# A change to a kernel

A Trainium2 kernel in raw Bass. Each change is traced through the code before it is run; then its result is given, and at the end why.

## The inputs

From the reference program:

~~~python
kernel_name = 'mk_xattn_ffn_d4_seqx_r8_d59ff1'
~~~

The reference program's inputs, by name, type and shape:

~~~text
x: float32 [4, 256, 128]
ctx_1024: float32 [4, 64, 128]
fside_SxS2_0: float32 [256, 64]
mask_BxS_bf1: bool [4, 256]
L0_xattn_Wq: float32 [128, 128]
L0_xattn_Wk: float32 [128, 128]
L0_xattn_Wv: float32 [128, 128]
L0_xattn_Wo: float32 [128, 128]
L0_ffn_Wr: float32 [128, 8]
L0_ffn_W1: float32 [8, 128, 512]
L0_ffn_W2: float32 [8, 512, 128]
L1_xattn_fm_w: float32 [8, 8]
L1_xattn_fm_b: float32 [8]
L1_xattn_fc_w: float32 [128, 256]
L1_xattn_fc_b: float32 [128]
L1_ffn_gate_w: float32 [16, 128]
L1_ffn_Wg: float32 [16, 512, 128]
L1_ffn_Wu: float32 [16, 512, 128]
L1_ffn_Wd: float32 [16, 128, 512]
L1_ffn_Sg: float32 [256, 128]
L1_ffn_Su: float32 [256, 128]
L1_ffn_Sd: float32 [128, 256]
L2_xattn_W_q: float32 [128, 128]
L2_xattn_W_k: float32 [128, 128]
L2_xattn_W_v: float32 [128, 128]
L2_xattn_W_o: float32 [128, 128]
L2_ffn_Wr: float32 [128, 16]
L2_ffn_Wg: float32 [16, 128, 64]
L2_ffn_Wu: float32 [16, 128, 64]
L2_ffn_Wd: float32 [16, 64, 128]
L2_ffn_Sg: float32 [128, 128]
L2_ffn_Su: float32 [128, 128]
L2_ffn_Sd: float32 [128, 128]
L3_xattn_Wq: float32 [16, 128, 64]
L3_xattn_Wk: float32 [16, 128, 64]
L3_xattn_Wv: float32 [16, 128, 64]
L3_xattn_Wo: float32 [1024, 128]
L3_ffn_router_w: float32 [8, 128]
L3_ffn_gate_w: float32 [8, 352, 128]
L3_ffn_up_w: float32 [8, 352, 128]
L3_ffn_down_w: float32 [8, 128, 352]
~~~

## The kernel

This version passes the check below. Parts that the changes do not touch are left out, as marked.

~~~python
import math
from contextlib import ExitStack
import concourse.bass as bass
from concourse import mybir
ALU = mybir.AluOpType
ACT = mybir.ActivationFunctionType
AX = mybir.AxisListType
F32 = mybir.dt.float32
BF16 = mybir.dt.bfloat16
I32 = mybir.dt.int32
U8 = mybir.dt.uint8
P = 128
D = 128
TOK = 1024
T = TOK // P
B = 4
# ... lines 17 to 20 left out
HALF = TOK // 2
# ... lines 22 to 32 left out
F3_UNIT = 2 * F3_I + 3 * 128
BLOCKS = 15
WMAX = 3 * 512
def build(nc, x_in, ctxT, fside, qmask, aw0, aw1, fmT, fmb, fcb, aw2, aw3,
          wr0, wr1, wr2, wr3, fw0, fw1, fw2, fw3, sh1, sh2, out):
    with ExitStack() as ctx:
        def sb(name, shape, dt=F32):
            return ctx.enter_context(nc.sbuf_tensor(name, shape, dt))
        sems = {}
        def S(name):
            if name not in sems:
                sems[name] = ctx.enter_context(nc.semaphore(name.replace(" ", "_")))
            return sems[name]
        bank = [ctx.enter_context(nc.psum_tensor(f"bank{i}", [P, 512], F32)) for i in range(8)]
# ... lines 47 to 53 left out
        neghalf = sb("neghalf", [P, T])
# ... lines 55 to 60 left out
        chan_i = sb("chan_i", [P, 1], I32)
        sgn_i = sb("sgn_i", [P, 1], I32)
        sgn = sb("sgn", [P, 1])
        mod16 = sb("mod16", [P, 1])
# ... lines 65 to 71 stand in the diff
        qm8 = sb("qm8", [P, T], U8)
        qm = sb("qm", [P, T])
        aw0_sb = sb("aw0_sb", [P, 4, D])
        aw1_sb = sb("aw1_sb", [P, 2, D])
# ... lines 76 to 79 left out
        w3 = wbig[:, 0:8 * F3_UNIT]
        fmrep = sb("fmrep", [P, 9])
# ... lines 82 to 88 stand in the diff
        kblk = sb("kblk", [P, 2, TOK])
# ... lines 90 to 96 left out
        PT = sb("PT", [P, 2, 2, 512])
# ... lines 98 to 102 left out
        table_try = sb("table_try", [P, 1])
# ... lines 104 to 106 left out
        xb2 = wring[:, 2, 1024:1536].rearrange("p (j k d) -> p j k d", j=2, k=2)
        xbT2 = wring[:, 3, 1024:1536].rearrange("p (j q) -> p j q", j=2)
        qT2 = PT[:, 0, 0, :].rearrange("p (j q) -> p j q", j=2)
        rd2 = PT[:, 0, 1, :].rearrange("p (j q) -> p j q", j=2)
        ob2 = PT[:, 1, 0, :].rearrange("p (j q) -> p j q", j=2)
# ... lines 112 to 118 left out
        rd1 = PT[:, 0, 0, :].rearrange("p (c q) -> p c q", c=2)
        ob1 = PT[:, 0, 1, :].rearrange("p (c q) -> p c q", c=2), PT[:, 1, 0, :].rearrange("p (c q) -> p c q", c=2)
# ... lines 121 to 124 left out
        ones1 = sb("ones1", [P, 2, 16])
# ... lines 126 to 149 left out
        sg = sb("sg", [P, 2, 512])
        hh = PT[:, :, :, :].rearrange("p a b n -> p (a b) n")
# ... lines 152 to 157 left out
        xgr = sb("xgr", [P, 4, D + 16])
# ... lines 159 to 168 stand in the diff
        small = [v.rearrange("p (t e c) -> p t e c", t=T, e=e) for v, e in ((kblk_bf[:, 1, 0:T * 8 * 16], 8), (lg_bf[:, 0, 0:T * P], 16))]
        large = [v.rearrange("p (t e c) -> p t e c", t=T, e=e) for v, e in ((kblk_bf[:, 0, 0:T * 8 * 24], 8), (kblk_bf[:, 0, :], 16))]
        b_num = lg_bf[:, 1, :].rearrange("p (t s k e c) -> p t s k e c", t=T, s=2, k=2, e=4)
        a_num = [v.rearrange("p (t e c) -> p t e c", t=T, e=16) for v in (kblk_bf[:, 1, 0:T * P], lg_bf[:, 1, 0:T * P])]
# ... lines 173 to 175 left out
        idx = sb("idx", [P, 16], I32)
        second = sb("second", [P, T * 8])
        tile_of = sb("tile_of", [P, T * 8])
# ... lines 179 to 183 left out
        spread0 = sb("spread0", [96, 2, 8, 16])
# ... lines 185 to 191 stand in the diff
            return xgr0[rows, b, cols] if b < 15 else xgr0_last[rows, b - 15, cols]
# ... lines 193 to 195 left out
        ysum = lg[:, :, :, :].rearrange("p j h k -> p (j h k)").rearrange("p (c t d) -> p c t d", c=2, t=T)
# ... lines 197 to 201 left out
        rowd = nc.dram_tensor("rows1", (TOK, D + 16), F32, kind="Internal").ap()
        rowd0 = nc.dram_tensor("rows0", (TOK, D + 8), F32, kind="Internal").ap()
        yd = nc.dram_tensor("choices0", (2 * TOK, D), F32, kind="Internal").ap()
        xd = nc.dram_tensor("residual1", (TOK, D), F32, kind="Internal").ap()
        xd_odd = nc.dram_tensor("residual1_odd", (TOK, D), F32, kind="Internal").ap()
        rowd3 = nc.dram_tensor("rows3", (TOK, 2 * D), F32, kind="Internal").ap()
# ... lines 208 to 218 left out
        num3 = kblk_bf[:, 1, 0:T * 2 * BLOCKS].rearrange("p (t k b) -> p t k b", t=T, k=2)
# ... lines 220 to 225 left out
        eoff = sb("eoff", [P, BLOCKS], I32)
# ... lines 227 to 229 left out
        pos = sb("pos", [P, T], I32)
# ... lines 231 to 252 left out
        def _(sp):
            x_t = x_in.rearrange("(t p) d -> p t d", p=P)
            sp.dma_start(x[:, 0:4, :], x_t[:, 0:4, :]).then_inc(S("x_in"), 16)
# ... lines 256 to 260 left out
                sp.dma_start(wr_sb[i][:, :], w).then_inc(S("wr_in"), 16)
# ... lines 262 to 268 stand in the diff
            sp.dma_start(sh2_sb[:, :, :], sh2).then_inc(S("sh_in"), 16)
# ... lines 270 to 276 left out
            sp.dma_start(yd.rearrange("(p b) d -> p b d", p=P), rowpad[:, :].unsqueeze(1).broadcast_to([P, 2 * T, D])
                         ).then_inc(S("padded"), 16)
            sp.dma_start(xd_odd.rearrange("(p b) d -> p b d", p=P), rowpad[:, :].unsqueeze(1).broadcast_to([P, T, D])
# ... lines 280 to 286 stand in the diff
            sp.dma_start(rowd0_t[:, :, D:D + 8], rq[:, 0:NP[0]].rearrange("p (t e) -> p t e", t=T)).then_inc(S("rows_in"), 16)
# ... lines 288 to 292 left out
                load_weights(1, u, u)
# ... lines 294 to 303 stand in the diff
            sp.dma_start(rowd_t[:, :, D:D + 16], rq[:, :].rearrange("p (t e) -> p t e", t=T)).then_inc(S("rows_in"), 16)
            sp.wait_ge(S("x_shared"), 2)
            sp.dma_start(xd_t, x[:, :, :]).then_inc(S("x_stored"), 16)
# ... lines 307 to 311 left out
            for u in range(2):
# ... lines 313 to 319 stand in the diff
                sp.dma_start(ysum[:, 0, half, :], xd_odd_t[:, half, :]).then_inc(S(landed), 16)
            sp.wait_ge(S("attn_done"), 3)
            for e in range(5, 8):
                sp.dma_start(w3[:, e * F3_UNIT:(e + 1) * F3_UNIT], fw3[e]).then_inc(S("w3_in"), 16)
            for u in range(2, 8):
                sp.wait_ge(S("down2"), done_value(2, u - 2))
                load_weights(2, u, u % 2)
# ... lines 327 to 333 stand in the diff
            sp.dma_start(rowd3_t[:, :, 0:D], xn[:, :, :]).then_inc(S("rows_in"), 16)
            sp.wait_ge(S("out_done"), 16 * BLOCKS)
        @block.gpsimd
        def _(pool):
            step = [0]
            def chain(ins):
                ins.then_inc(S("pool_step"), 1)
                step[0] += 1
                pool.wait_ge(S("pool_step"), step[0])
            chain(pool.memset(neghalf[:, :], -0.5))
            chain(pool.memset(ident[:, :], 0.0))
            chain(pool.affine_select(out=ident[:, :], in_=ident[:, :], compare_op=ALU.not_equal, fill=1.0,
                                     base=0, pattern=[[-1, P]], channel_multiplier=1))
            chain(pool.memset(hm8[:, :], 1.0))
            chain(pool.affine_select(out=hm8[:, :], in_=hm8[:, :], compare_op=ALU.is_ge, fill=0.0,
                                     base=0, pattern=[[-8, 16]], channel_multiplier=1))
            pool.affine_select(out=hm8[:, :], in_=hm8[:, :], compare_op=ALU.is_ge, fill=0.0,
                               base=7, pattern=[[8, 16]], channel_multiplier=-1).then_inc(S("const"), 1)
            pool.wait_ge(S("const"), 1)
            def later_constants():
                pool.memset(rowpad[:, :], 0.0).then_inc(S("rowpad"), 1)
# ... lines 355 to 369 stand in the diff
                                         base=0, pattern=[[1, P]], channel_multiplier=-1))
                chain(pool.memset(mx1[:, :, :, :], 0.0))
                chain(pool.memset(ones1[:, :, :], 0.0))
# ... lines 373 to 453 left out
            for layer in range(4):
# ... lines 455 to 462 left out
                elif layer in attn_layers:
# ... lines 464 to 469 stand in the diff
                            pool.tensor_tensor(out=pr[:, j], in0=pr[:, j],
# ... lines 471 to 499 left out
        def _(pe):
# ... lines 501 to 592 left out
            def attention(layer):
# ... lines 594 to 648 left out
                for t in range(-2, T + 1):
# ... lines 650 to 665 left out
# ... lines 666 to 672 stand in the diff
                pe.wait_ge(S("less"), 1)
                def query(b):
                    if b:
                        pe.wait_ge(S("mxT1"), b)
                    for k in range(2):
                        pe.wait_ge(S("xb2"), 2 * b + k + 1)
# ... lines 679 to 702 left out
                def scores(b):
                    pe.wait_ge(S("mxT1"), b + 1)
                    for r in range(2):
# ... lines 706 to 712 left out
                        for i in range(4):
                            rows = slice(32 * i, 32 * i + 32)
                            mm = pe.matmul(bank[i][:, r * 256:(r + 1) * 256], less[rows, r].rearrange("p s k -> p (s k)"),
# ... lines 716 to 729 stand in the diff
# ... lines 730 to 736 left out
                def project(b):
                    pe.wait_ge(S("ob2"), b + 1)
# ... lines 739 to 746 stand in the diff
                features(0)
                keep_busy(4, 6)
                row_scores(0, 0)
                keep_busy(3, 6)
# ... lines 751 to 754 left out
                for b in range(-1, B):
                    if b + 2 < B:
                        query(b + 2)
                    if b + 1 < B:
# ... lines 759 to 769 stand in the diff
# ... lines 770 to 773 left out
            def attention2():
                pe.wait_ge(S("wqT"), 1)
                keys3()
                def turn(b):
                    if b >= 1:
                        pe.wait_ge(S("xbT2"), 4 + b)
                    for k in range(2):
                        pe.wait_ge(S("xb2"), 8 + 2 * b + k + 1)
                        mm = pe.transpose(bank[4][:, k * P:(k + 1) * P], xb2[:, b % 2, k, :], ident[:, :])
                    mm.then_inc(S("xT2_mm"), 1)
# ... lines 784 to 800 left out
                def sums(b):
                    pe.wait_ge(S("clip2"), 2 * b + 2)
                    if b >= 1:
                        pe.wait_ge(S("res2"), 8 + 2 * b)
                    for r in range(2):
                        for j in range(4):
                            mm = pe.matmul(bank[7][32 * j:32 * j + 32, 0:256], ones2[:, r, :], pe2[b % 2][:, j, r * 256:(r + 1) * 256],
                                           start=(r == 0), stop=(r == 1), skip_group_check=True)
                    mm.then_inc(S("o2_mm"), 1)
# ... lines 810 to 817 left out
                def project(b):
                    pe.wait_ge(S("ob2"), 4 + b + 1)
                    for k in range(2):
# ... lines 821 to 831 stand in the diff
                turn(1)
# ... lines 833 to 836 left out
                for b in range(B):
                    if b + 1 < B:
                        scores(b + 1)
                    if b + 2 < B:
                        turn(b + 2)
                    if b == 0:
                        keep_half(6)
                    sums(b)
# ... lines 845 to 850 stand in the diff
# ... lines 851 to 884 left out
            def keep_busy(n, free):
                for _ in range(n):
                    pe.matmul(bank[free][:, :], zero_bf[:, 0:P], zero_bf[:, :], start=True, stop=True)
# ... lines 888 to 927 left out
                def down(s):
                    e, m = divmod(s, 4)
                    pe.wait_ge(S("x_h"), s + 1)
                    if m == 0 and e >= 2:
                        pe.wait_ge(S("yT0"), e - 1)
                    pe.matmul(bank[6 + e % 2][:, 0:CAP[0]], wring[:, e % 4, 512 + m * P:512 + (m + 1) * P], hh[:, s % 4, 0:CAP[0]],
                              start=(m == 0), stop=(m == 3)).then_inc(S("x_down"), 1)
# ... lines 935 to 959 left out
                def up(q, wg, wu, u):
                    r, cols = q % 2, slice((q % 2) * 512, (q % 2 + 1) * 512)
                    pe.wait_ge(S("h2"), q + (CREDIT - 1))
                    pe.matmul(bank[2 * r][:, :], wg, xnT[:, cols], start=True, stop=True)
                    if u is not None:
                        pe.matmul(bank[4 + r][:, :], pair_of[:, u, :, :].rearrange("p s m -> p (s m)"), gT3[:, cols],
                                  start=True, stop=True)
                    pe.matmul(bank[2 * r + 1][:, :], wu, xnT[:, cols], start=True, stop=True).then_inc(S("gu2"), 1)
                def down(q, wd):
                    pe.wait_ge(S("h2"), q + (CREDIT + 1))
                    pe.matmul(bank[6 + q % 2][:, :], wd, hh[:, q % 2, :], start=False, stop=False,
                              skip_group_check=True).then_inc(S("down2"), 1)
# ... lines 972 to 1004 left out
            def experts3():
# ... lines 1006 to 1011 left out
                for t in range(T):
                    if t % 4 == 0:
                        pe.wait_ge(S("num_t"), 2 + t // 4 + 1)
                    mm = pe.matmul(bank[4][:, 0:2 * BLOCKS], in_block[:, t, :], num3[:, t].rearrange("p k b -> p (k b)"),
                                   start=(t == 0), stop=(t == T - 1))
# ... lines 1017 to 1023 stand in the diff
# ... lines 1024 to 1029 left out
                def up(b):
                    pe.wait_ge(S("x_Tc"), 24 + b + 1)
                    if b >= 2:
                        pe.wait_ge(S("x_sg"), 16 + b - 1)
                    pe.matmul(bank[2 + b % 2][:, 0:F3_I], x3T[:, b % 2, :], w3[:, bass.ds(base[b], F3_I)], start=True, stop=True)
                    if b >= 2:
                        pe.wait_ge(S("x_h"), 48 + b - 1)
                    pe.matmul(bank[4 + b % 2][:, 0:F3_I], x3T[:, b % 2, :], w3[:, bass.ds(base[b] + F3_I, F3_I)],
                              start=True, stop=True).then_inc(S("x_up"), 1)
# ... lines 1039 to 1045 left out
                def down(b):
                    pe.wait_ge(S("x_hTc"), 16 + b + 1)
                    if b:
                        pe.wait_ge(S("eo"), 36 + b)
                    for m in range(3):
                        mm = pe.matmul(bank[7][:, 0:D], hT3[:, b % 2, m * P:(m + 1) * P],
                                       w3[:, bass.ds(base[b] + (2 * F3_I + m * P), D)], start=(m == 0), stop=(m == 2))
                    mm.then_inc(S("x_down"), 1)
# ... lines 1054 to 1063 left out
            def shared1():
                def up(s, which):
                    m, n = s % 2, s // 2
                    if s >= 2:
                        pe.wait_ge(S("sg1") if which == 0 else S("h1"), s - 1)
                    mm = pe.matmul(bank[2 * m + which][:, :], sh1_sb[:, 2 * which + m, :], xnT[:, n * 512:(n + 1) * 512], start=True, stop=True)
                    if which == 1:
                        mm.then_inc(S("gu1"), 1)
                def down(t):
                    pe.wait_ge(S("h1"), 2 * (t // 4) + 2)
                    for m in range(2):
                        mm = pe.matmul(bank[6 + t // 4][:, (t % 4) * P:(t % 4 + 1) * P],
                                       hh[:, 2 * (t // 4) + m, (t % 4) * P:(t % 4 + 1) * P], sh1_sb[:, 4 + m, :],
                                       start=(m == 0), stop=(m == 1), skip_group_check=True)
                    if t % 4 == 3:
                        mm.then_inc(S("down1"), 1)
                return up, down
            def shared1_first():
                up, down = shared1()
                pe.wait_ge(S("sh_in"), 32)
                up(0, 0)
# ... lines 1085 to 1095 stand in the diff
                    return v[:, t].rearrange("p e c -> p (e c)")
                pe.wait_ge(S("large"), 2)
                pe.wait_ge(S("a_p"), 1)
# ... lines 1099 to 1105 stand in the diff
                pe.matmul(bank[4][:, 0:16], spread[:, :, :].rearrange("p a b -> p (a b)"), hm8[:, :], start=True, stop=True
                          ).then_inc(S("idx_mm"), 1)
                keep_busy(8, 0)
# ... lines 1109 to 1172 left out
        def _(act):
# ... lines 1174 to 1186 left out
                    copy(v[64 * s:64 * s + 64, :, :, s, 0:ND[0]], src[64 * s:64 * s + 64, :, :, s, :]).then_inc(S("v_sb"), 1)
# ... lines 1188 to 1193 stand in the diff
                        for s in range(2):
                            act.activation(kb2[:, :, r, s, :], bank[0][:, 0:BK].rearrange("p (b k) -> p b k", b=B), ACT.Copy,
                                           scale=hm4[:, 2 * r + s:2 * r + s + 1]).then_inc(S("projT"), 1)
# ... lines 1197 to 1313 left out
            def attention2():
# ... lines 1315 to 1320 left out
                def exps(b):
                    if b >= 2:
                        act.wait_ge(S("o2_mm"), 8 + 2 * b - 2)
# ... lines 1324 to 1330 stand in the diff
                exps(0)
# ... lines 1332 to 1339 left out
            def normed(layer):
# ... lines 1341 to 1343 left out
                if layer < 3:
                    act.wait_ge(S("r_shift"), layer + 1)
                    act.activation(rl[:, 0:NP[layer]], rp[:, 0:NP[layer]], ACT.Exp).then_inc(S("r_exp"), 1)
            def gated(layer, func, q, s, k):
                act.wait_ge(S(f"h{layer}"), q + (CREDIT - 1))
                act.wait_ge(S(f"gu{layer}"), q + 1)
                act.activation(sg[0:k, s % 2, :], bank[2 * (s % 2)][0:k, :], func).then_inc(S(f"sg{layer}"), 1)
# ... lines 1351 to 1357 stand in the diff
                    if p >= 2:
# ... lines 1359 to 1362 left out
                for s in range(32):
# ... lines 1364 to 1371 left out
                    act.activation(hh[:, s % 4, 0:CAP[0]], bank[s % 2][:, 0:CAP[0]], ACT.Relu).then_inc(S("x_h"), 1)
            def experts1():
                act.activation(table_try[:, :], neghalf[:, 0:1], ACT.Gelu)
                def gelu1(s):
                    act.wait_ge(S("gu1"), s + 1)
                    if s >= 2:
                        act.wait_ge(S("h1"), s - 1)
                    act.activation(sg[:, s % 2, :], bank[2 * (s % 2)][:, :], ACT.Gelu).then_inc(S("sg1"), 1)
# ... lines 1380 to 1386 stand in the diff
                        act.wait_ge(S("x_up"), 32 + e - 1)
                    copy(xgT[:, e % 2, :], bank[4][:, 0:P]).then_inc(S("x_Tc"), 1)
                def gelu(e):
# ... lines 1390 to 1392 left out
                    act.activation(sg[:, e % 2, :], bank[e % 2][:, :], ACT.Gelu).then_inc(S("x_sg"), 1)
                def turned_hidden(e):
# ... lines 1395 to 1397 left out
                    copy(hh[:, 2 + e % 2, :], bank[5 + e % 2][:, :]).then_inc(S("x_hTc"), 1)
# ... lines 1399 to 1461 left out
        def _(dve):
            step = [0]
            def chain(ins):
                ins.then_inc(S("dve_step"), 1)
                step[0] += 1
                dve.wait_ge(S("dve_step"), step[0])
# ... lines 1468 to 1558 left out
                def norm_x(g, j, t):
                    if layer == 3 and t in (0, 4):
                        dve.wait_ge(S("ln_rstd"), ln_count(6, t // 4))
                    dve.wait_ge(S("at_xT"), g + 1)
                    dve.tensor_scalar(xa[:, j, :], x[:, t, :], mv[:, t, 0:1], rstd[:, bass.ds(t, 1)], ALU.subtract,
                                      ALU.mult).then_inc(S("at_xn"), 1)
# ... lines 1565 to 1602 left out
                def residual(g, j, t):
                    if layer == 3:
                        dve.wait_ge(S("at_o"), g + 3)
                        y = bank[6 + j][:, 0:D]
                    else:
                        dve.wait_ge(S("at_y"), g + 3)
                        y = bank[6 + j][:, 256:256 + D]
                    dve.tensor_tensor(x[:, t, :], y, x[:, t, :], ALU.add).then_inc(S("at_res"), 1)
# ... lines 1611 to 1633 left out
            def attention1():
# ... lines 1635 to 1637 left out
                def norm_x(b):
                    if b in (0, 2):
                        dve.wait_ge(S("ln_rstd"), ln_count(2, b // 2))
                    for k in range(2):
                        t = 2 * b + k
                        if b >= 2 and k == 0:
                            dve.wait_ge(S("xT2_mm"), b - 1)
                        dve.tensor_scalar(xb1[:, b % 2, k, :], x[:, t, :], mv[:, t, 0:1], rstd[:, t:t + 1], ALU.subtract,
                                          ALU.mult).then_inc(S("xb2"), 1)
                def maxima(b):
                    for k in range(2):
                        dve.wait_ge(S("s1_mm"), 4 * b + 2 * k + 2)
                        for g in range(2):
                            if b and k + g == 0:
                                dve.wait_ge(S("mxT1_mm"), b)
                            dve.tensor_reduce(mx1[:, k, 2 * g:2 * g + 2, 0:4].rearrange("p i (c s) -> p i c s", c=2),
                                              bank[4 + g][:, :].rearrange("p (c i s k) -> p i c s k", c=2, i=2, s=2),
# ... lines 1655 to 1661 stand in the diff
                        dve.wait_ge(S("y2_mm"), b - 1)
# ... lines 1663 to 1668 stand in the diff
                def batch_stats(b):
                    dve.wait_ge(S("res2"), 2 * b + 2)
                    for t in range(2 * b, 2 * b + 2):
                        tile_stats(t)
                norm_x(0)
# ... lines 1674 to 1688 stand in the diff
                def norm_x(b):
                    if b in (0, 2):
                        dve.wait_ge(S("ln_rstd"), ln_count(4, b // 2))
                    for k in range(2):
# ... lines 1693 to 1695 left out
                        dve.tensor_scalar(xb2[:, b % 2, k, :], x[:, t, :], mv[:, t, 0:1], rstd[:, t:t + 1], ALU.subtract,
                                          ALU.mult).then_inc(S("xb2"), 1)
                def clip(b):
                    for h in range(2):
                        dve.wait_ge(S("exp2"), 16 + 4 * b + 2 * h + 2)
                        dve.tensor_scalar(pe2[b % 2][:, 2 * h:2 * h + 2, :], pe2[b % 2][:, 2 * h:2 * h + 2, :], hi, lo, ALU.min,
                                          ALU.max).then_inc(S("clip2"), 1)
                def norm_out(b):
                    dve.wait_ge(S("o2_mm"), 8 + 2 * b + 1)
                    dve.reciprocal(rd2[:, b % 2, :], bank[7][:, 0:256]).then_inc(S("rd2"), 1)
                    dve.wait_ge(S("rd2"), 4 + b + 1)
                    dve.wait_ge(S("o2_mm"), 8 + 2 * b + 2)
                    if b >= 2:
                        dve.wait_ge(S("y2_mm"), 4 + b - 1)
                    dve.tensor_tensor(ob2[:, b % 2, :], bank[6][:, 0:256], rd2[:, b % 2, :], ALU.mult).then_inc(S("ob2"), 1)
                def residual(b):
                    dve.wait_ge(S("y2_mm"), 4 + b + 1)
                    for k in range(2):
                        t = 2 * b + k
                        dve.scalar_tensor_tensor(out=x[:, t, :], in0=bank[7][:, k * D:(k + 1) * D], scalar=qm[:, t:t + 1], in1=x[:, t, :],
                                                 op0=ALU.mult, op1=ALU.add).then_inc(S("res2"), 1)
                def batch_stats(b):
                    dve.wait_ge(S("res2"), 8 + 2 * b + 2)
                    for t in range(2 * b, 2 * b + 2):
                        tile_stats(t)
                norm_x(0)
# ... lines 1722 to 1738 stand in the diff
                e = E[layer]
                chain(dve.tensor_reduce(rm[:, :], src, AX.X, ALU.max))
                chain(dve.tensor_tensor(ev(rk, layer), src, rm[:, :].unsqueeze(2).broadcast_to([P, T, e]), ALU.is_equal))
                chain(dve.tensor_tensor(ev(rk, layer), ev(rk, layer), rev[:, 0:e].unsqueeze(1).broadcast_to([P, T, e]), ALU.mult))
# ... lines 1743 to 1791 left out
            def index_lists(layer):
# ... lines 1793 to 1797 left out
                def one_hots(dst, digit, c):
                    return dve.tensor_tensor(dst, digit.unsqueeze(3).broadcast_to([P, T, e, c]),
                                             num_i[:, 0:c].unsqueeze(1).unsqueeze(1).broadcast_to([P, T, e, c]), ALU.is_equal)
# ... lines 1801 to 1808 stand in the diff
                                                ev(tile_of, 0)[:, :, 4 * g:4 * g + 4].unsqueeze(3).broadcast_to([P, T, 4, 16]), ALU.mult)
                    ins.then_inc(S("num_t"), 1)
# ... lines 1811 to 1817 left out
# ... lines 1818 to 1831 stand in the diff
# ... lines 1832 to 1836 left out
                dve.tensor_scalar(idx[:, :], bank[4][:, 0:16], -1.0, None, ALU.add).then_inc(S("idx"), 1)
            def places():
# ... lines 1839 to 1852 left out
                chain(dve.tensor_copy(pos[:, :], posf[:, :]))
                dve.tensor_scalar(slot_lo[:, :], pos[:, :], P - 1, None, ALU.bitwise_and)
                chain(dve.tensor_scalar(slot_hi[:, :], pos[:, :], 7, None, ALU.logical_shift_right))
# ... lines 1856 to 1862 stand in the diff
                    dve.tensor_tensor(in_block[:, tiles, :], of_slot[:, tiles].unsqueeze(2).broadcast_to([P, 4, P]),
                                      iota_row[:, :].unsqueeze(1).broadcast_to([P, 4, P]), ALU.is_equal).then_inc(S("num_t"), 1)
                mb = more[:, :].rearrange("p (b e) -> p b e", e=8)
                chain(dve.tensor_tensor(mb, upto[:, :].unsqueeze(1).broadcast_to([P, BLOCKS, 8]),
                                        blk_row[:, :].unsqueeze(2).broadcast_to([P, BLOCKS, 8]), ALU.is_le))
                chain(dve.tensor_reduce(ebf[:, :], mb, AX.X, ALU.add))
# ... lines 1869 to 1881 stand in the diff
                chain(dve.tensor_copy(parts[1], rest))
# ... lines 1883 to 1899 stand in the diff
                gates = ev(rq, layer)
# ... lines 1901 to 1947 left out
            def experts0():
# ... lines 1949 to 1953 left out
                for e in range(8):
# ... lines 1955 to 1970 left out
# ... lines 1971 to 1977 stand in the diff
                dve.wait_ge(S(("x_in", "x_back")[h]), 48)
                half = slice(4 * h, 4 * h + 4)
                chain(dve.tensor_tensor(x[:, half, :], x[:, half, :], ysum[:, 0, half, :], ALU.add))
            def experts1():
                def hidden(e):
# ... lines 1983 to 1985 left out
                    dve.scalar_tensor_tensor(out=hh[:, e % 2, :], in0=bank[2 + e % 2][:, :], scalar=xgr[:, e % 4, D + e:D + e + 1],
                                             in1=sg[:, e % 2, :], op0=ALU.mult, op1=ALU.mult).then_inc(S("x_h"), 1)
                def finish(e):
                    dve.wait_ge(S("x_down"), 32 + e + 1)
# ... lines 1990 to 1996 stand in the diff
# ... lines 1997 to 2118 left out
~~~

## The check

Each version is built for the chip and then run in the instruction-level simulator with its race detector on. The run must end, and the outputs must be finite and agree with the reference within bounds. A version can fail by a data race, a semaphore race, a deadlock, NaN or inf, wrong values, a read of memory that it has not written, or a refusal by the build. The simulator fills memory that was never written with NaN and refuses most reads of bytes that still belong to an earlier tile.

## Change 1, to the kernel above

~~~diff
--- before.py
+++ after.py
@@ -65,7 +65,6 @@
         mod8_i = sb("mod8_i", [P, 1], I32)
         rev = sb("rev", [P, 16])
         zero_bf = sb("zero_bf", [P, 512], BF16)
-        ones_row = sb("ones_row", [1, P])
         ctx_sb = sb("ctx_sb", [P, BK])
         ctx_dup = sb("ctx_dup", [P, B, 2, KEYS])
         fside_sb = sb("fside_sb", [P, 2, KEYS])
@@ -82,7 +81,7 @@
         fm2 = sb("fm2", [P, 2, 8, 2, 8])
         fmb_all = sb("fmb_all", [P, 8])
         bias_col = sb("bias_col", [P, 1])
-        fcb_row = sb("fcb_row", [1, D])
+        fcb_all = sb("fcb_all", [P, D])
         A = sb("A", [P, B, H, KEYS])
         Vb = sb("Vb", [P, B * PAIRS * 128])
         projT = sb("projT", [P, 2, BK])
@@ -159,10 +158,7 @@
         sl_i = sb("sl_i", [P, 3, P], I32)
         num_i = sb("num_i", [P, 24], I32)
         tok_p1 = sb("tok_p1", [P, 1])
-        tok8 = sb("tok8", [P, 1])
-        tok16 = sb("tok16", [P, 1])
-        tile_no = sb("tile_no", [P, T])
-        tile_p1 = sb("tile_p1", [P, T])
+        tile128 = sb("tile128", [P, T])
         row8 = sb("row8", [P, 8])
         lg_bf = lg[:, :, :, :].bitcast(BF16).rearrange("p j h k -> p j (h k)")
         kblk_bf = kblk[:, :, :].bitcast(BF16)
@@ -185,7 +181,6 @@
         empty = sb("empty", [P, 20])
         to_row = sb("to_row", [P, 20], I32)
         from_row = sb("from_row", [P, 20], I32)
-        row_lo = sb("row_lo", [P, 20], I32)
         xgr0 = A_flat[:, 0:15 * (D + 8)].rearrange("p (b c) -> p b c", b=15)
         xgr0_last = kblk[:, 1, 0:5 * (D + 8)].rearrange("p (b c) -> p b c", b=5)
         def gathered0(rows, b, cols):
@@ -262,7 +257,7 @@
             sp.dma_start(aw1_sb[:, :, :], aw1).then_inc(S("aw1_in"), 16)
             sp.dma_start(fmrep[:, :], fmT).then_inc(S("aw1_in"), 16)
             sp.dma_start(fmb_all[:, :], fmb.rearrange("(a e) -> a e", a=1).broadcast_to([P, 8])).then_inc(S("aw1_in"), 16)
-            sp.dma_start(fcb_row[:, :], fcb.rearrange("(a e) -> a e", a=1)).then_inc(S("aw1_in"), 16)
+            sp.dma_start(fcb_all[:, :], fcb.rearrange("(a e) -> a e", a=1).broadcast_to([P, D])).then_inc(S("aw1_in"), 16)
             sp.dma_start(qm8[:, :], qmask).then_inc(S("aw2_in"), 16)
             sp.dma_start(aw2_sb[:, :, :], aw2).then_inc(S("aw2_in"), 16)
             sp.dma_start(sh1_sb[:, :, :], sh1).then_inc(S("sh_in"), 16)
@@ -280,7 +275,7 @@
                          ).then_inc(S("padded"), 16)
             sp.wait_ge(S("attn_done"), 1)
             load_weights(0, 3, 3)
-            rowd0_t = rowd0.rearrange("(p t) c -> p t c", t=T)
+            rowd0_t = rowd0.rearrange("(t p) c -> p t c", p=P)
             sp.wait_ge(S("f_xn"), T)
             sp.dma_start(rowd0_t[:, :, 0:D], xn[:, :, :]).then_inc(S("rows_in"), 16)
             sp.wait_ge(S("probs"), 1)
@@ -294,10 +289,12 @@
             for p in range(2):
                 sp.wait_ge(S(f"sent{p}"), 2 * 5 * 16)
             for h in range(2):
-                sp.dma_start(ysum[:, :, 4 * h:4 * h + 4, :], yd.rearrange("(p c t) d -> p c t d", c=2, t=T)[:, :, 4 * h:4 * h + 4, :]
-                             ).then_inc(S(f"y_in{h}"), 16)
-            rowd_t = rowd.rearrange("(p t) c -> p t c", p=P)
-            xd_t = xd.rearrange("(p t) d -> p t d", p=P)
+                for c in range(2):
+                    sp.dma_start(ysum[:, c, 4 * h:4 * h + 4, :],
+                                 yd[c * TOK + h * HALF:c * TOK + (h + 1) * HALF, :].rearrange("(t p) d -> p t d", p=P)
+                                 ).then_inc(S(f"y_in{h}"), 16)
+            rowd_t = rowd.rearrange("(t p) c -> p t c", p=P)
+            xd_t = xd.rearrange("(t p) d -> p t d", p=P)
             sp.wait_ge(S("f_xn"), 2 * T)
             sp.dma_start(rowd_t[:, :, 0:D], xn[:, :, :]).then_inc(S("rows_in"), 16)
             sp.wait_ge(S("probs"), 2)
@@ -313,7 +310,7 @@
                 load_weights(2, u, u)
             for p in range(2):
                 sp.wait_ge(S(f"sent{p}"), 160 + 8 * 16)
-            xd_odd_t = xd_odd.rearrange("(p t) d -> p t d", p=P)
+            xd_odd_t = xd_odd.rearrange("(t p) d -> p t d", p=P)
             for h, landed in enumerate(("x_in", "x_back")):
                 half = slice(4 * h, 4 * h + 4)
                 sp.dma_start(x[:, half, :], xd_t[:, half, :]).then_inc(S(landed), 16)
@@ -327,7 +324,7 @@
             sp.wait_ge(S("down2"), done_value(2, 7))
             for e in range(5):
                 sp.dma_start(w3[:, e * F3_UNIT:(e + 1) * F3_UNIT], fw3[e]).then_inc(S("w3_in"), 16)
-            rowd3_t = rowd3.rearrange("(p t) c -> p t c", p=P)
+            rowd3_t = rowd3.rearrange("(t p) c -> p t c", p=P)
             sp.wait_ge(S("attn_done"), 4)
             sp.dma_start(rowd3_t[:, :, D:2 * D], x[:, :, :]).then_inc(S("rows_in"), 16)
             sp.wait_ge(S("f_xn"), 4 * T)
@@ -355,15 +352,11 @@
                 chain(pool.memset(zrow8[:, :], 0.0))
                 chain(pool.iota(num_i[:, :], pattern=[[1, 24]], base=0, channel_multiplier=0))
                 chain(pool.iota(tok_p1[:, :], pattern=[[1, 1]], base=1, channel_multiplier=1, allow_small_or_imprecise_dtypes=True))
-                chain(pool.iota(tok8[:, :], pattern=[[1, 1]], base=0, channel_multiplier=T, allow_small_or_imprecise_dtypes=True))
-                chain(pool.iota(tok16[:, :], pattern=[[1, 1]], base=0, channel_multiplier=2 * T, allow_small_or_imprecise_dtypes=True))
-                chain(pool.iota(tile_no[:, :], pattern=[[1, T]], base=0, channel_multiplier=0, allow_small_or_imprecise_dtypes=True))
-                chain(pool.iota(tile_p1[:, :], pattern=[[1, T]], base=1, channel_multiplier=0, allow_small_or_imprecise_dtypes=True))
+                chain(pool.iota(tile128[:, :], pattern=[[P, T]], base=0, channel_multiplier=0, allow_small_or_imprecise_dtypes=True))
                 chain(pool.iota(odd64[:, :].rearrange("p (q r) -> p q r", r=2), pattern=[[0, 4], [64, 2]], base=0, channel_multiplier=0,
                                 allow_small_or_imprecise_dtypes=True))
                 chain(pool.iota(k128[:, :], pattern=[[P, 8]], base=0, channel_multiplier=0, allow_small_or_imprecise_dtypes=True))
                 chain(pool.iota(blk_row[:, :], pattern=[[1, BLOCKS]], base=0, channel_multiplier=0, allow_small_or_imprecise_dtypes=True))
-                chain(pool.memset(ones_row[:, :], 1.0))
                 chain(pool.memset(zero_bf[:, :], 0.0))
                 chain(pool.memset(ones_bf[:, :], 1.0))
                 chain(pool.affine_select(out=tri_bf[:, :], in_=ones_bf[:, :], compare_op=ALU.is_ge, fill=0.0,
@@ -464,6 +457,11 @@
                     if layer != 3:
                         clear_values(layer)
                     rsqrt(2 * layer)
+                    if layer == 1:
+                        pool.wait_ge(S("aw1_in"), 64)
+                        for t in range(T):
+                            pool.wait_ge(S("xb2"), t + 1)
+                            pool.tensor_tensor(out=x[:, t, :], in0=x[:, t, :], in1=fcb_all[:, :], op=ALU.add).then_inc(S("biased"), 1)
                     if layer == 3:
                         def normalise(t, j, g):
                             pool.wait_ge(S("pden"), t + 1)
@@ -666,7 +664,7 @@
                     if layer != 3 and t >= 1:
                         project(G0 + t - 1, (t - 1) % 2)
             def attention1():
-                pe.wait_ge(S("y_in0"), 16)
+                pe.wait_ge(S("y_in0"), 32)
                 keep_busy(16, 7)
                 pe.wait_ge(S("projT"), 8)
                 pe.wait_ge(S("v_sb"), 2 + 8)
@@ -716,14 +714,16 @@
                                            mxT1[rows, b % 2, :], start=False, stop=True)
                             if r == 1:
                                 mm.then_inc(S("s2_mm"), 1)
+                def sum_bank(b):
+                    return 4 if b == B - 1 else 7
                 def sums(b):
-                    if b >= 1:
+                    if 1 <= b < B - 1:
                         pe.wait_ge(S("res2"), 2 * b)
                     for c in range(2):
                         for i in range(4):
                             if c == 0:
                                 pe.wait_ge(S("exp2"), 4 * b + i + 1)
-                            mm = pe.matmul(bank[7][32 * i:32 * i + 32, c * 256:(c + 1) * 256], ones1[:, :, :].rearrange("p s n -> p (s n)"),
+                            mm = pe.matmul(bank[sum_bank(b)][32 * i:32 * i + 32, c * 256:(c + 1) * 256], ones1[:, :, :].rearrange("p s n -> p (s n)"),
                                            pe2[b % 2][:, i, c * 256:(c + 1) * 256], start=True, stop=True, skip_group_check=True)
                     mm.then_inc(S("o2_mm"), 1)
                 def values(b):
@@ -739,8 +739,7 @@
                     for k in range(2):
                         y = bank[7][:, k * D:(k + 1) * D]
                         for c in range(2):
-                            pe.matmul(y, ob1[b % 2][:, c, k * P:(k + 1) * P], aw1_sb[:, c, :], start=(c == 0), stop=False)
-                        mm = pe.matmul(y, ones_row[:, :], fcb_row[:, :], start=False, stop=True)
+                            mm = pe.matmul(y, ob1[b % 2][:, c, k * P:(k + 1) * P], aw1_sb[:, c, :], start=(c == 0), stop=(c == 1))
                     mm.then_inc(S("y2_mm"), 1)
                 query(0)
                 keep_busy(2, 6)
@@ -759,11 +758,14 @@
                         scores(b + 1)
                     if b + 2 < B:
                         features(b + 2)
+                    if b == B - 2:
+                        sums(b + 1)
+                        keep_busy(2, 5)
                     if b >= 0:
                         project(b)
                     if b + 2 < B:
                         row_scores(b + 2, 0)
-                    if b + 1 < B:
+                    if b + 2 < B:
                         sums(b + 1)
                     if b + 2 < B:
                         row_scores(b + 2, 1)
@@ -821,11 +823,10 @@
                         mm = pe.matmul(bank[7][:, k * D:(k + 1) * D], ob2[:, b % 2, k * P:(k + 1) * P], aw2_sb[:, 3, :],
                                        start=True, stop=True)
                     mm.then_inc(S("y2_mm"), 1)
-                pe.wait_ge(S("projT"), 16 + 4)
+                pe.wait_ge(S("projT"), 20 + 8)
+                keep_busy(6, 3)
+                turn(0)
                 pe.wait_ge(S("a_sb"), 22 + 8)
-                pe.wait_ge(S("x_in"), 48)
-                keep_busy(8, 6)
-                turn(0)
                 keep_half(4)
                 queries(0)
                 keep_half(4)
@@ -845,6 +846,8 @@
                     values(b)
                     if b + 2 < B:
                         queries(b + 2)
+                    else:
+                        keep_busy(4, 4)
                     project(b)
             def normed(layer):
                 for t in range(T):
@@ -1017,7 +1020,9 @@
                 mm.then_inc(S("tok_mm"), 1)
                 pe.wait_ge(S("block_experts"), 1)
                 _, base = nc.values_load_multi_w_load_instructions(eoff[0:1, 0:BLOCKS], engines=(mybir.EngineType.PE,),
-                                                                   min_val=0, max_val=7 * F3_UNIT)
+                                                                   min_val=0, max_val=7 * F3_UNIT,
+                                                                   skip_runtime_bounds_check_because=
+                                                                   "eoff is min(count, 7) * F3_UNIT with a count of at least 0")
                 pe.wait_ge(S("w3_in"), 16 * 8)
                 pe.wait_ge(S("pos"), 1)
                 keep_busy(8, 6)
@@ -1085,11 +1090,10 @@
                 up(0, 1)
             def shared1_beside(i):
                 up, down = shared1()
-                if i < 6:
-                    up(1 + i // 2, i % 2)
-                else:
-                    down(2 * i - 12)
-                    down(2 * i - 11)
+                for s, which in (((1, 0),), ((1, 1),), ((2, 0),), ((2, 1),), ((3, 0),), ((3, 1),), (), (), (), ())[i]:
+                    up(s, which)
+                for t in ((), (), (), (), (0,), (1,), (2, 3), (4, 5), (6, 7), ())[i]:
+                    down(t)
             def experts1():
                 out = bank[5][:, 0:256]
                 def ab(v, t):
@@ -1099,7 +1103,7 @@
                 for t in range(T):
                     pe.matmul(out, ab(a_num[0], t), ab(large[1], t), start=(t == 0), stop=False)
                 pe.wait_ge(S("num_t"), 2)
-                for t in range(T):
+                for t in range(1, T):
                     mm = pe.matmul(out, ab(a_num[1], t), ab(large[1], t), start=False, stop=(t == T - 1))
                 mm.then_inc(S("tok_mm"), 1)
                 pe.wait_ge(S("spread"), 2)
@@ -1188,6 +1192,7 @@
             def prep(layer):
                 nd = ND[layer]
                 if layer == 2:
+                    act.activation(table_try[:, :], neghalf[:, 0:1], ACT.Exp)
                     act.wait_ge(S("attn_done"), 2)
                     act.wait_ge(S("proj"), 11 + 1)
                     for r in range(2):
@@ -1324,7 +1329,6 @@
                     for i in range(4):
                         act.wait_ge(S("s2_mm"), 16 + 4 * b + i + 1)
                         act.activation(pe2[b % 2][:, i, :], bank[i][:, :], ACT.Exp, scale=SCALE[2]).then_inc(S("exp2"), 1)
-                act.activation(table_try[:, :], neghalf[:, 0:1], ACT.Exp)
                 turned(0)
                 queries(0)
                 turned(1)
@@ -1351,7 +1355,7 @@
             def experts0():
                 act.wait_ge(S("small"), 1)
                 for g in range(2):
-                    ins = act.activation(b_num[:, :, g, 0], small[0][:, :, 4 * g:4 * g + 4, :], ACT.Copy, scale=tok16[:, 0:1])
+                    ins = act.activation(b_num[:, :, g, 0], small[0][:, :, 4 * g:4 * g + 4, :], ACT.Copy, scale=tok_p1[:, 0:1])
                 ins.then_inc(S("b_p"), 1)
                 def turned_in(p, i):
                     act.wait_ge(S("x_T"), 2 * p + i + 1)
@@ -1380,7 +1384,7 @@
                 for s in range(4):
                     gelu1(s)
                 act.wait_ge(S("small"), 2)
-                act.activation(a_num[0], small[1], ACT.Copy, scale=tok8[:, 0:1]).then_inc(S("a_p"), 1)
+                act.activation(a_num[0], small[1], ACT.Copy, scale=tok_p1[:, 0:1]).then_inc(S("a_p"), 1)
                 def turned_in(e):
                     act.wait_ge(S("x_T"), 8 + e + 1)
                     if e >= 2:
@@ -1655,7 +1659,7 @@
                                               AX.X, ALU.max).then_inc(S("mx1"), 1)
                 def norm_out(b):
                     dve.wait_ge(S("o2_mm"), 2 * b + 1)
-                    dve.reciprocal(rd1, bank[7][:, :].rearrange("p (c q) -> p c q", c=2)).then_inc(S("rd2"), 1)
+                    dve.reciprocal(rd1, bank[4 if b == B - 1 else 7][:, :].rearrange("p (c q) -> p c q", c=2)).then_inc(S("rd2"), 1)
                     dve.wait_ge(S("rd2"), b + 1)
                     dve.wait_ge(S("o2_mm"), 2 * b + 2)
                     if b >= 2:
@@ -1663,6 +1667,7 @@
                     dve.tensor_tensor(ob1[b % 2], bank[6][:, :].rearrange("p (c q) -> p c q", c=2), rd1, ALU.mult).then_inc(S("ob2"), 1)
                 def residual(b):
                     dve.wait_ge(S("y2_mm"), b + 1)
+                    dve.wait_ge(S("biased"), 2 * b + 2)
                     for k in range(2):
                         t = 2 * b + k
                         dve.tensor_tensor(x[:, t, :], bank[7][:, k * D:(k + 1) * D], x[:, t, :], ALU.add).then_inc(S("res2"), 1)
@@ -1674,15 +1679,20 @@
                 norm_x(1)
                 second_half()
                 maxima(0)
-                for b in range(B):
-                    if b + 1 < B:
-                        maxima(b + 1)
+                norm_x(2)
+                for b in range(B - 1):
+                    maxima(b + 1)
+                    norm_out(b)
+                    if b + 3 < B:
+                        norm_x(b + 3)
                     if b >= 1:
                         batch_stats(b - 1)
-                    if b + 2 < B:
-                        norm_x(b + 2)
-                    norm_out(b)
-                    residual(b)
+                    if b + 1 < B - 1:
+                        residual(b)
+                norm_out(B - 1)
+                residual(B - 2)
+                batch_stats(B - 2)
+                residual(B - 1)
                 batch_stats(B - 1)
             def attention2():
                 lo, hi = math.exp(-CLIP), math.exp(CLIP)
@@ -1722,17 +1732,15 @@
                 norm_x(1)
                 half_stats(1)
                 half_variances(1)
+                clip(0)
+                norm_x(2)
+                norm_x(3)
                 for b in range(B):
-                    clip(b)
-                    if b >= 1:
-                        residual(b - 1)
-                    if b + 2 < B:
-                        norm_x(b + 2)
                     norm_out(b)
-                    if b >= 1:
-                        batch_stats(b - 1)
-                residual(B - 1)
-                batch_stats(B - 1)
+                    if b + 1 < B:
+                        clip(b + 1)
+                    residual(b)
+                    batch_stats(b)
             def ev(t, layer):
                 return t[:, 0:NP[layer]].rearrange("p (t e) -> p t e", t=T)
             def onehot_of_max(layer, src, dst):
@@ -1801,8 +1809,8 @@
                 if layer == 0:
                     one_hots(small[0], lo, 16).then_inc(S("small"), 1)
                     one_hots(large[0], hi, 24).then_inc(S("large"), 1)
-                    chain(dve.scalar_tensor_tensor(out=ev(tile_of, 0), in0=ev(second, 0), scalar=float(T),
-                                                   in1=tile_p1[:, :].unsqueeze(2).broadcast_to([P, T, 8]), op0=ALU.mult, op1=ALU.add))
+                    chain(dve.scalar_tensor_tensor(out=ev(tile_of, 0), in0=ev(second, 0), scalar=float(TOK),
+                                                   in1=tile128[:, :].unsqueeze(2).broadcast_to([P, T, 8]), op0=ALU.mult, op1=ALU.add))
                     dve.wait_ge(S("small"), 1)
                     for g in range(2):
                         ins = dve.tensor_tensor(b_num[:, :, g, 1], small[0][:, :, 4 * g:4 * g + 4, :],
@@ -1818,14 +1826,12 @@
                     chain(dve.tensor_scalar(empty[:, :], bank[4][:, 0:20], 0.0, float(1 << 20), ALU.is_equal, ALU.mult))
                     chain(dve.scalar_tensor_tensor(out=to_row[:, :], in0=bank[4][:, 0:20], scalar=-1.0, in1=empty[:, :],
                                                    op0=ALU.add, op1=ALU.add))
-                    dve.tensor_scalar(from_row[:, :], to_row[:, :], 2 * T * (P - 1), 1, ALU.bitwise_and, ALU.logical_shift_right)
-                    chain(dve.tensor_scalar(row_lo[:, :], to_row[:, :], T - 1, None, ALU.bitwise_and))
-                    dve.tensor_tensor(from_row[:, :], from_row[:, :], row_lo[:, :], ALU.bitwise_or).then_inc(S("idx"), 1)
+                    dve.tensor_scalar(from_row[:, :], to_row[:, :], TOK - 1, None, ALU.bitwise_and).then_inc(S("idx"), 1)
                     return
                 one_hots(small[1], hi, 8).then_inc(S("small"), 1)
                 one_hots(large[1], lo, 16).then_inc(S("large"), 1)
                 dve.wait_ge(S("small"), 2)
-                dve.tensor_tensor(a_num[1], small[1], tile_p1[:, :].unsqueeze(2).unsqueeze(3).broadcast_to([P, T, 16, 8]), ALU.mult
+                dve.tensor_tensor(a_num[1], small[1], tile128[:, :].unsqueeze(2).unsqueeze(3).broadcast_to([P, T, 16, 8]), ALU.mult
                                   ).then_inc(S("num_t"), 1)
                 dve.wait_ge(S("tok_mm"), 2)
                 chain(dve.tensor_tensor(own[:, :, :], bank[5][:, 0:256].rearrange("p (e b) -> p e b", e=16),
@@ -1856,7 +1862,7 @@
                 dve.tensor_copy(of_slot[:, :], slot_lo[:, :])
                 chain(dve.tensor_tensor(num3[:, :, 0], slot_hi[:, :].unsqueeze(2).broadcast_to([P, T, BLOCKS]),
                                         num_i[:, 0:BLOCKS].unsqueeze(1).broadcast_to([P, T, BLOCKS]), ALU.is_equal))
-                chain(dve.tensor_tensor(num3[:, :, 1], num3[:, :, 0], tile_no[:, :].unsqueeze(2).broadcast_to([P, T, BLOCKS]), ALU.mult))
+                chain(dve.tensor_tensor(num3[:, :, 1], num3[:, :, 0], tile128[:, :].unsqueeze(2).broadcast_to([P, T, BLOCKS]), ALU.mult))
                 chain(dve.tensor_scalar(num3[:, :, 0], num3[:, :, 0], tok_p1[:, 0:1], None, ALU.mult))
                 for h in range(2):
                     tiles = slice(4 * h, 4 * h + 4)
@@ -1869,13 +1875,13 @@
                 dve.tensor_scalar(eoff[:, :], ebf[:, :], 7.0, float(F3_UNIT), ALU.min, ALU.mult).then_inc(S("block_experts"), 1)
                 dve.wait_ge(S("tok_mm"), 3)
                 tok, tile = bank[4][:, 0:BLOCKS], bank[4][:, BLOCKS:2 * BLOCKS]
-                chain(dve.tensor_scalar(empty[:, 0:BLOCKS], tok, -1.0, float(T), ALU.add, ALU.mult))
+                chain(dve.tensor_scalar(empty[:, 0:BLOCKS], tok, -1.0, None, ALU.add))
                 chain(dve.tensor_tensor(to_row[:, 0:BLOCKS], tile, empty[:, 0:BLOCKS], ALU.add))
                 dve.tensor_scalar(from_row[:, 0:BLOCKS], to_row[:, 0:BLOCKS], TOK - 1, None, ALU.bitwise_and).then_inc(S("idx"), 1)
-                chain(dve.tensor_scalar(empty[:, 0:BLOCKS], tile, float(P), -1.0, ALU.mult, ALU.add))
-                chain(dve.tensor_tensor(empty[:, 0:BLOCKS], tok, empty[:, 0:BLOCKS], ALU.add))
-                chain(dve.tensor_scalar(to_row[:, 0:BLOCKS], tok, 0.0, float(1 << 20), ALU.is_equal, ALU.mult))
-                dve.tensor_tensor(to_row[:, 0:BLOCKS], to_row[:, 0:BLOCKS], empty[:, 0:BLOCKS], ALU.add).then_inc(S("pos"), 1)
+                chain(dve.tensor_scalar(empty[:, 0:BLOCKS], tok, 0.0, float(1 << 20), ALU.is_equal, ALU.mult))
+                chain(dve.tensor_tensor(empty[:, 0:BLOCKS], empty[:, 0:BLOCKS], tile, ALU.add))
+                dve.scalar_tensor_tensor(out=to_row[:, 0:BLOCKS], in0=tok, scalar=-1.0, in1=empty[:, 0:BLOCKS],
+                                         op0=ALU.add, op1=ALU.add).then_inc(S("pos"), 1)
             def split(src, rest, parts):
                 chain(dve.tensor_copy(parts[0], src))
                 chain(dve.tensor_tensor(rest, src, parts[0], ALU.subtract))
@@ -1883,17 +1889,15 @@
                 chain(dve.tensor_tensor(rest, rest, parts[1], ALU.subtract))
                 chain(dve.tensor_copy(parts[2], rest))
             def shared1_beside(i):
-                if i % 2:
-                    s = i // 2
-                    if s == 4:
-                        return
-                    dve.wait_ge(S("sg1"), s + 1)
-                    dve.tensor_tensor(hh[:, s, :], bank[2 * (s % 2) + 1][:, :], sg[:, s % 2, :], ALU.mult).then_inc(S("h1"), 1)
-            def add_shared1():
-                for c in range(2):
+                if i >= 8:
+                    c = i - 8
                     dve.wait_ge(S("down1"), c + 1)
                     dve.tensor_tensor(x[:, 4 * c:4 * c + 4, :], bank[6 + c][:, :].rearrange("p (t d) -> p t d", t=4),
                                       x[:, 4 * c:4 * c + 4, :], ALU.add).then_inc(S("x_shared"), 1)
+                elif i % 2:
+                    s = i // 2
+                    dve.wait_ge(S("sg1"), s + 1)
+                    dve.tensor_tensor(hh[:, s, :], bank[2 * (s % 2) + 1][:, :], sg[:, s % 2, :], ALU.mult).then_inc(S("h1"), 1)
             def search(layer):
                 n, e = NP[layer], E[layer]
                 cap = float(CAP[layer])
@@ -1971,7 +1975,7 @@
                     gate(4, p, slice(0, P), e, bank[5][:, 2 * P:3 * P])
                 dve.wait_ge(S("eo"), 20)
             def add_choices(h):
-                dve.wait_ge(S(f"y_in{h}"), 16)
+                dve.wait_ge(S(f"y_in{h}"), 32)
                 for c in range(2):
                     chain(dve.tensor_tensor(x[:, 4 * h:4 * h + 4, :], ysum[:, c, 4 * h:4 * h + 4, :], x[:, 4 * h:4 * h + 4, :], ALU.add))
             def add_outputs1(h):
@@ -1990,7 +1994,6 @@
                     if e >= 3:
                         dve.wait_ge(S(f"sent{(e - 3) % 2}"), 160 + 16 * ((e - 3) // 2 + 1))
                     dve.tensor_copy(eo[:, e % 3, :], bank[7][:, 0:D]).then_inc(S("eo"), 1)
-                add_shared1()
                 hidden(0)
                 for e in range(16):
                     if e + 1 < 16:
~~~

### Trace

1. The diff in order.
 - Allocations: `ones_row`, `fcb_row`, `tok8`, `tok16`, `tile_no`, `tile_p1`, `row_lo` go; `fcb_all` and `tile128` come.
 - SP: `fcb` is broadcast to 128 partitions under `aw1_in`. The row tables, `xd` and `yd` change from `(p t)` to `(t p)` order, and `y_in{h}` now gets two DMAs.
 - Pool: one iota for `tile128`; at layer 1 it adds `fcb_all` into `x`, with increments on `biased`.
 - PE attention1: `y_in0` at 32; `sum_bank` gives bank 4 to the last batch; the bias matmul goes; `sums(3)` moves before `project(2)`.
 - PE attention2: changed waits and filler matmuls in banks 3 and 4.
 - PE later: a reason for skipping a bounds check; a `shared1_beside` table; the second index loop starts at t=1.
 - ACT: the Exp table touch moves; scales become `tok_p1`.
 - DVE: attention1 and attention2 are reordered; index arithmetic is in the new order; the shared add moves into `shared1_beside`.

2. Index arithmetic, layer 0. The sum is `tok_p1` + `tile_of` = (p+1) + 1024·second + 128·t. The bf16 factors are at most 128 and 1920 = 15·128, both exact in 8 significant bits. Token p=5, t=3, second choice gives 6+1024+384 = 1414, then 1413 after the -1. `from_row` = 1413 & 1023 = 389 = 3·128+5, which is its row in `(t p)`. SP reads choice c from `yd[c * TOK + h * HALF ...]`, so row 1413 goes to c=1, half 0, t=3, p=5. An empty slot gives 1048575, masked to 1023, in bounds. Consistent.

3. Layers 1 and 3. `a_num[1]` holds 128·t, which is zero at t=0, so `range(1, T)` drops only a zero product; start stays on the first loop and stop on t=7. In layer 3, tok-1+tile is the same row for gather and scatter, and `rowd3_t` is `(t p)`. The last `scalar_tensor_tensor` has one PSUM operand, `tok`, and one SBUF operand. Its overwrite of `to_row` follows two chained instructions after the read into `from_row`. No fault.

4. Counts on `y_in{h}`: two DMAs of 16 each, and both readers wait for 32, the full count. Closed.

5. Does the Pool bias race with DVE on `x`? Pool waits `S("xb2"), t + 1`. `norm_x` increments `xb2` once per tile in tile order, after reading `x[:, t, :]`; `second_half()` comes before `norm_x(2)`, so tiles 4 to 7 are complete by then. `residual(b)` waits `biased` ≥ 2b+2. `norm_x(3)` supplies xb2=8 without needing `biased`, since it precedes `residual(0)`. The four shown increments on `aw1_in` total 64. `fcb_all` is SBUF, legal for GpSimd. This holds on both sides.

6. PE order in attention1 over the changed loop. At b=-1: `sums(0)`. At b=0: `project(0)`, `sums(1)`. At b=1: `project(1)`, `sums(2)`. At b=2: `scores(3)`, `sums(3)`, `project(2)`. At b=3: `project(3)`. The `values` calls are in lines left out. The wait in `sums` is now `if 1 <= b < B - 1`, so `sums(1)` waits res2 ≥ 2, `sums(2)` waits res2 ≥ 4, and `sums(3)` waits on no `res2`.

7. Is bank 4 free for `sums(3)`? The maxima read banks 4 and 5. `scores(3)` first waits `mxT1` ≥ 4, the turned maxima of the last batch. That turning consumes all of `maxima(3)`'s output, although its own wait is left out. On the shown dependency bank 4 has been read.

8. DVE order in attention1. b=0: `maxima(1)`, `norm_out(0)`, `norm_x(3)`, `residual(0)`. b=1: `maxima(2)`, `norm_out(1)`, `batch_stats(0)`, `residual(1)`. b=2: `maxima(3)`, `norm_out(2)`, `batch_stats(1)`, with no residual because 3 < 3 is false. Then `norm_out(3)`, `residual(2)`, `batch_stats(2)`, `residual(3)`, `batch_stats(3)`.

9. Bank 7 at the end: who holds `project(3)` back until `residual(2)` has read? `project(2)` writes `bank[7][:, k * D:(k + 1) * D]`, columns 0 to 255, after `ob2` ≥ 3, and raises `y2_mm` to 3. `residual(2)` reads those columns after y2_mm ≥ 3 and biased ≥ 6. `project(3)` writes the same columns. Its only wait, at the top of a body that is shown completely, is `pe.wait_ge(S("ob2"), b + 1)`, that is `ob2` ≥ 4.

10. The fourth `ob2` increment comes from `norm_out(3)`, which now precedes `residual(2)` on DVE. So `ob2` = 4 says nothing about `residual(2)`. Previously `norm_out(3)` came after `residual(2)` in the loop, and `sums(3)` waited res2 ≥ 6; the diff removed both. `norm_out(3)` waits y2_mm ≥ 2, which protects `ob1`, not bank 7.

11. Could another wait on PE cover it? Between `project(2)` and `project(3)` the shown calls are guarded by `b + 2 < B`, false at b=2 and b=3. What remains is unchanged lines left out, probably `values(3)`. `values(3)` has to finish before `norm_out(3)` can get o2_mm ≥ 8, and `norm_out(3)` precedes `residual(2)`. A wait for `residual(2)` (res2 = 6) before `values(3)` would therefore make a cycle: a deadlock, not a guard. A wait placed after `values(3)` would be possible only in an unseen line, and none is printed.

12. The timing meets it as well. When `norm_out(3)` completes, DVE begins `residual(2)` (two tensor_tensor reads of bank 7) while PE is released to write bank 7. The Trainium skill on PSUM says a TensorE write and a VectorE read of one bank and quadrant at once raise a collision, and that hardware does not arbitrate. `project(3)`'s first matmul uses start=True and overwrites columns 0 to 127.

13. Remaining places. In attention2, `sums(b)` keeps its res2 ≥ 8+2b wait, and DVE runs `residual(b)` before `norm_out(b+1)`, so bank 7 is ordered there. In `shared1_beside`, `down(4)` at i=7 needs h1 ≥ 4, supplied by DVE at i=7 from `up(3,1)` at i=5; its interleaving with the search is left out.

14. Weighing. Index renumbering and the bias move hold. The unordered pair is PE `project(3)` writing bank 7 against DVE `residual(2)` reading it, present on every schedule and met in layer 1. Wrong values would only follow from the same overlap, so the forecast is that the race detector stops on a data race in bank 7.

Verdict before the run: it fails with a data race (chance of passing: 8 in 100).

### Result

The version failed with a data race.

~~~text
PsumBankConflict: PSUM bank conflict (core 0): PE WRITE(bank7) and the earlier DVE READ(bank7) both use PSUM bank 7, partitions 0-31, and nothing orders them: the earlier instruction is DVE instruction #348 and engine PE is only synchronized with DVE instructions through #346.
Prior Instruction I-5422 : DVE TensorTensor out=[dt.float32@x_set+640:[[1024, 128], [1, 128]]] in=[dt.float32@bank7_set+128:[[512, 128], [1, 128]], dt.float32@x_set+640:[[1024, 128], [1, 128]]] op=AluOpType.add  update:S[res2]++1
Current Instruction I-1823 :  PE Matmult wait:S[ob2]>=4 out=[dt.float32@bank7_set:[[512, 128], [1, 128]]] in=[dt.float32@aw1_sb_set:[[256, 128], [1, 128]], dt.float32@PT_set+1024:[[2048, 128], [1, 128]]] start_tensor_calc=True stop_tensor_calc=False tile_size=(128, 128) tile_position=(0, 0) 
~~~

## Trying a fix

Steps 9 and 10 found this. DVE #348 reads `bank7_set+128` into `x_set+640`, tile 5, so it is `residual(2)` at k=1. PE's `S[ob2]>=4` write is `project(3)`, ordered only through #346. It needs `res2` at 6, which nothing printed supplies.

~~~diff
--- before.py
+++ after.py
@@ -737,4 +737,6 @@
                 def project(b):
                     pe.wait_ge(S("ob2"), b + 1)
+                    if b == B - 1:
+                        pe.wait_ge(S("res2"), 2 * b)
                     for k in range(2):
                         y = bank[7][:, k * D:(k + 1) * D]
~~~

`res2` reaches 6 only when both reads of `residual(2)` are complete. Those reads need `y2_mm` at 3 and `biased` at 6, neither of which depends on `project(3)`, so no cycle arises. `values(3)` likely precedes `project(3)`, as `ob2` at 4 already demands. Batches 1 and 2 stay ordered by the waits in `sums`. The main risk is a later fault hidden so far, in the reordered `attention2`, its filler matmuls or the shared expert. Chance of passing: 84 in 100.

The patched version passed the check.

The run confirms that the wait in `project` closes the reported pair and that no cycle or later fault shows in the check; the patched version was not run on a chip. It cures the fault and gives up the overlap of `project(3)` with `residual(2)`. "which nothing printed supplies" is false of the count: printed `residual(2)` raises `res2` to 6; only the wait was missing. The place of `values(3)` was a guess at left-out lines.

## Why change 1 failed

The deciding rule is in the message and on the Trainium skill's PSUM page: two engines on one bank and quadrant need an order, even at different columns. Before the change, DVE's loop order and the `res2` wait in `sums(3)` gave it. A chip could be harmed if the accesses meet: the page reports wrong data for such overlaps, and `project(3)` can overwrite columns 0 to 127 before `residual(2)` reads them. That loss was not run.

The trace in hindsight. The trace's forecast was right, and steps 9 and 10 decided it.

Step 11 has a false phrase: "the shown calls are guarded by `b + 2 < B`". At b=3 `scores` is guarded by `b + 1 < B`, that is 4 < 4, also false, and `if b == B - 2` guards the moved `sums`; the conclusion stands.

Step 11 guessed "probably `values(3)`" from left-out lines. The message settles its doubt about an unseen wait, since PE is synchronized only through #346. Steps 12 and 14 say that the timing meets the overlap; the message reports only that nothing orders the two accesses, and no times are printed. Step 7 rested on the turning's own wait, which is left out, and step 5 on the left-out `second_half()`; the patched version keeps both arrangements and passed.

To carry over. When a change moves a semaphore's increment ahead of a PSUM access on the same engine, or removes a wait, recheck whether another engine's next access to that bank and quadrant is still ordered after it, even at other columns.
